# A change to a kernel

A Trainium2 kernel in raw Bass for eight cores. Each change is traced through the code before it is run; then its result is given, and at the end why.

## The inputs

From the reference program:

~~~python
kernel_name = 'mk_rec_standalone_d1_rec_r8_338394'
_drawn_inputs = setup_inputs
def setup_inputs(seed: int=0):
    np.random.seed(seed)
    _w = jnp.asarray
    def _rec_inputs():
        import jax
        import jax.numpy as jnp
        _rk = jax.random.key(seed)
        r_dense_features = -0.000520686 + 1.00062 * jax.random.normal(jax.random.fold_in(_rk, 1), (2048, 512), jnp.float32)
        r_sparse_features = jax.random.randint(jax.random.fold_in(_rk, 2), (26, 2048, 50), 0, 12500, jnp.int32)
        return (r_dense_features, r_sparse_features)
    r_dense_features, r_sparse_features = _rec_inputs()
    def _L0_rec_setup():
        import jax, jax.numpy as jnp
        import numpy as np
        NUM_TABLES = 26
        NUM_EMB = 12500
        EMB_DIM = 64
        DENSE_DIM = 512
        BATCH = 512
        BAG = 50
        HIDDEN_OUT = 512
        def _mlp(x, w1, b1, w2, b2):
            h = jax.nn.relu(x @ w1.T + b1)
            return jax.nn.relu(h @ w2.T + b2)
        key = jax.random.key(seed)
        ks = jax.random.split(key, 12)
        dense_features = jax.random.normal(ks[0], (BATCH, DENSE_DIM), dtype=jnp.float32)
        sparse_features = jax.random.randint(ks[1], (NUM_TABLES, BATCH, BAG), 0, NUM_EMB, dtype=jnp.int64)
        emb_tables = jax.random.normal(ks[2], (NUM_TABLES, NUM_EMB, EMB_DIM), dtype=jnp.float32) * 0.01
        d_w1 = jax.random.normal(ks[3], (DENSE_DIM, DENSE_DIM), dtype=jnp.float32) * (1.0 / np.sqrt(DENSE_DIM))
        d_b1 = jnp.zeros((DENSE_DIM,), dtype=jnp.float32)
        d_w2 = jax.random.normal(ks[4], (EMB_DIM, DENSE_DIM), dtype=jnp.float32) * (1.0 / np.sqrt(DENSE_DIM))
        d_b2 = jnp.zeros((EMB_DIM,), dtype=jnp.float32)
        feat_dim = EMB_DIM * NUM_TABLES + EMB_DIM
        o_w1 = jax.random.normal(ks[5], (HIDDEN_OUT, feat_dim), dtype=jnp.float32) * (1.0 / np.sqrt(feat_dim))
        o_b1 = jnp.zeros((HIDDEN_OUT,), dtype=jnp.float32)
        o_w2 = jax.random.normal(ks[6], (1, HIDDEN_OUT), dtype=jnp.float32) * (1.0 / np.sqrt(HIDDEN_OUT))
        o_b2 = jnp.zeros((1,), dtype=jnp.float32)
        return dict(dense_features=dense_features, sparse_features=sparse_features, emb_tables=emb_tables, d_w1=d_w1, d_b1=d_b1, d_w2=d_w2, d_b2=d_b2, o_w1=o_w1, o_b1=o_b1, o_w2=o_w2, o_b2=o_b2)
    _L0_rec_all = _L0_rec_setup()
    _L0_rec_in = {k: v for k, v in _L0_rec_all.items() if k in ('emb_tables', 'd_w1', 'd_b1', 'd_w2', 'd_b2', 'o_w1', 'o_b1', 'o_w2', 'o_b2')}
    del _L0_rec_all
    return {'r_dense_features': r_dense_features, 'r_sparse_features': r_sparse_features, 'L0_rec_emb_tables': _L0_rec_in['emb_tables'], 'L0_rec_d_w1': _L0_rec_in['d_w1'], 'L0_rec_d_b1': _L0_rec_in['d_b1'], 'L0_rec_d_w2': _L0_rec_in['d_w2'], 'L0_rec_d_b2': _L0_rec_in['d_b2'], 'L0_rec_o_w1': _L0_rec_in['o_w1'], 'L0_rec_o_b1': _L0_rec_in['o_b1'], 'L0_rec_o_w2': _L0_rec_in['o_w2'], 'L0_rec_o_b2': _L0_rec_in['o_b2']}
def setup_inputs(seed=0):
    import zlib
    import numpy as np
    out = dict(_drawn_inputs(seed))
    spreads = {'L0_rec_d_b1': (0.0, 0.1), 'L0_rec_d_b2': (0.0, 0.1), 'L0_rec_o_b1': (0.0, 0.1)}
    factors = {}
    for name, (base, spread) in spreads.items():
        noise = np.random.default_rng([zlib.crc32(name.encode()), seed]).standard_normal(out[name].shape)
        drawn = base * np.exp(spread * noise) if base else spread * noise
        out[name] = jnp.asarray(drawn.astype(out[name].dtype))
    for name, factor in factors.items():
        out[name] = (out[name] * factor).astype(out[name].dtype)
    return out
~~~

## The kernel

This version passes the check below. Lines that stand in the diff are not repeated here, as marked.

~~~python
from contextlib import ExitStack
import numpy as np
import concourse.bass as bass
import concourse.mybir as mybir
P = 128
ALU = mybir.AluOpType
ACT = mybir.ActivationFunctionType
AXX = mybir.AxisListType.X
F32 = mybir.dt.float32
F32R = mybir.dt.float32r
BF16 = mybir.dt.bfloat16
U8 = mybir.dt.uint8
U16 = mybir.dt.uint16
I32 = mybir.dt.int32
CORES = 8
NT, NV, D = 26, 12500, 64
ROWS, BAG = 2048, 50
DI, HID = 512, 512
NB = ROWS // CORES
UNITS = NB // P
GATHERED = 4
NS = NT - GATHERED
LOW = -(-NV // P)
NVP = P * LOW
# ... lines 25 to 34 stand in the diff
K1 = IDX_ROWS + 1
ONES = float(np.uint32(0x3F803F80).view(np.float32))
# ... lines 37 to 90 stand in the diff
    def dram(name, shape, dt=F32, kind="ExternalInput"):
        return nc.dram_tensor(name, shape, dt, kind=kind).ap()
    tables = dram("tables", [NT, NVP, D])
    pair_idx = dram("pair_idx", [NS, IDX_ROWS, PAIRS], I32)
    bag_idx_in = dram("bag_idx", [P, GATHERS * BAG], I32)
    dense_t = dram("dense_t", [DI, NB])
    dw1_t = dram("dw1_t", [DI, DI])
    dw2_t = dram("dw2_t", [DI, D])
    db1 = dram("db1", [P, DI // P])
    db2 = dram("db2", [D, 1])
    ow1_first = dram("ow1_first", [D + 1, HID])
    ow1_counted = dram("ow1_counted", [NS, P, HID])
    ow1_gathered = dram("ow1_gathered", [GATHERED * D, HID])
    ow2_in = dram("ow2", [P, HID])
    ob2_in = dram("ob2", [P, 1])
    out = dram("out", [NB, 1], kind="ExternalOutput")
    with ExitStack() as ctx:
        def sb(name, shape, dt):
            return ctx.enter_context(nc.sbuf_tensor(name, shape, dt))
        def sem(name):
# ... lines 111 to 119 stand in the diff
        iota = sb("iota", [P, P, 2], U16)
        ident = sb("ident", [P, P], F32)
        feat_t = sb("feat_t", [P, W_RING, NB], F32)
        w1 = sb("w1", [P, W_RING, HID], F32)
        w_ends = sb("w_ends", [P, HID], F32)
# ... lines 125 to 131 stand in the diff
        ob2 = sb("ob2_sb", [P, 1], F32)
# ... lines 133 to 139 stand in the diff
        tails_set = sem("tails_set")
        last_tail_set = sem("last_tail_set")
        idx_loaded = sem("idx_loaded")
        digits_set = sem("digits_set")
        block_loaded = [sem(f"block_loaded{i}") for i in range(RAWS)]
        block_rounded = sem("block_rounded")
        block_split = sem("block_split")
        low_hot = sem("low_hot")
        high_hot = sem("high_hot")
# ... lines 149 to 155 stand in the diff
        bag_idx_loaded = sem("bag_idx_loaded")
        base_set = sem("base_set")
# ... lines 158 to 164 stand in the diff
        ones_set = sem("ones_set")
        w_loaded = [sem(f"w_loaded{i}") for i in range(W_RING)]
        first_w_loaded = sem("first_w_loaded")
        last_w_loaded = sem("last_w_loaded")
        first_hidden_added = sem("first_hidden_added")
        hidden_added = sem("hidden_added")
        hidden_ready = sem("hidden_ready")
        final_step = sem("final_step")
# ... lines 173 to 198 stand in the diff
                if t >= 1:
                    sp.wait_ge(digits_set, 2 * t)
                sp.dma_start(idx[0:IDX_ROWS, :], pair_idx[t]).then_inc(idx_loaded, 16)
            def load_block(n):
                t, b = divmod(n, BLOCKS)
                if n >= RAWS:
                    sp.wait_ge(block_split, n - RAWS + 1)
                sp.dma_start(raw[:, n % RAWS, :, :],
                             tables[t].rearrange("(p l) d -> p l d", l=LOW)[:, b * BL:(b + 1) * BL, :]) \
                  .then_inc(block_loaded[n % RAWS], 16)
            def load_weights(n):
                if n < W_RING:
                    sp.wait_ge(dense_product, 5)
                else:
                    sp.wait_ge(hidden_added, n - W_RING + 1)
                kind, i = order[n]
                rows = feature_rows(order[n])
                src = ow1_counted[i] if kind == "counted" else ow1_gathered[D * (i // UNITS):D * (i // UNITS + 1), :]
                sp.dma_start(w1[0:rows, n % W_RING, :], src).then_inc(w_loaded[n % W_RING], 16)
            load_idx(0)
            weights = 0
            for n in range(BLOCKS_ALL):
                while weights < len(order) and n >= BLOCKS and \
                        (weights < W_RING or features[order[weights - W_RING]] + 2 < block_due(n - RAWS) - DVE_LEAD):
                    load_weights(weights)
                    weights += 1
                load_block(n)
                if n % BLOCKS == 1 and n // BLOCKS + 1 < NS:
                    load_idx(n // BLOCKS + 1)
                if n == BLOCKS:
                    sp.wait_ge(dense_product, 5)
                    sp.dma_start(w_ends[0:D + 1, :], ow1_first).then_inc(first_w_loaded, 16)
                    sp.dma_start(ob2[:, :], ob2_in).then_inc(last_w_loaded, 16)
                if n == 2 * BLOCKS:
                    sp.wait_ge(first_hidden_added, 1)
                    sp.dma_start(w_ends[:, :], ow2_in).then_inc(last_w_loaded, 16)
            for n in range(weights, len(order)):
                load_weights(n)
            sp.wait_ge(final_step, 2 * UNITS + 1)
            sp.dma_start(out.rearrange("(k p) a -> p (k a)", p=P), y[:, :], allow_slow_non_contiguous=True) \
              .then_inc(y_stored, 16)
            sp.wait_ge(y_stored, 16)
        @block.gpsimd
        def _(pool):
            pool.dma_start(bag_idx[:, :], bag_idx_in).then_inc(bag_idx_loaded, 16)
# ... lines 244 to 250 stand in the diff
            pool.wait_ge(ones_set, 1)
            pool.memset(ident[:, :], 0.0).then_inc(consts_set, 1)
            pool.wait_ge(consts_set, 1)
            pool.affine_select(out=ident[:, :], in_=ident[:, :], compare_op=ALU.not_equal, fill=1.0,
                               base=0, pattern=[[-1, P]], channel_multiplier=1).then_inc(ident_ready, 1)
            pool.wait_ge(ident_ready, 1)
            pool.iota(base.rearrange("p (t n) -> p t n", t=GATHERED), pattern=[[NVP, GATHERED], [0, UNITS * BAG]],
                      base=NS * NVP, channel_multiplier=0).then_inc(base_set, 1)
            pool.wait_ge(base_set, 1)
            pool.wait_ge(bag_idx_loaded, 16)
            pool.tensor_tensor(bag_idx[:, :], bag_idx[:, :], base, ALU.add).then_inc(rows_ready, 1)
# ... lines 262 to 268 stand in the diff
                    pool.wait_ge(group_added, ADDS * g + max(k, 1))
                for n in range(m * GROUP, (m + 1) * GROUP):
                    j = n % GROUP
                    pool.indirect_dma_start(rows_in[:, m % GROUP_RING, j * D:(j + 1) * D], None, all_rows,
                                            bass.IndirectOffsetOnAxis(ap=bag_idx[:, n:n + 1], axis=0)) \
                        .then_inc(group_landed[m % GROUP_RING], 16)
            for i in range(GROUP_RING):
                pool.wait_ge(group_landed[i], 16 * GROUP * len(range(i, GATHERS * GROUPS, GROUP_RING)))
# ... lines 277 to 317 stand in the diff
                if o >= 2:
                    pe.wait_ge(dense_done, o - 1 if o < 4 else 4)
                for b in range(4):
                    if o < 4:
                        last = pe.matmul(hidden[o % 2][:, 0:NB], dw1[:, b, o * P:(o + 1) * P], x_t[:, b, :],
                                         start=(b == 0), stop=(b == 3))
                    else:
                        last = pe.matmul(hidden[0][0:D, 0:NB], dw2[:, b, :], dense_hid[b], start=(b == 0), stop=(b == 3))
# ... lines 326 to 338 stand in the diff
                rows = feature_rows(f)
                cols = slice(k * P, (k + 1) * P) if f[0] == "counted" else slice(0, P)
                if k == 0 or f[0] == "gathered":
                    pe.wait_ge(w_loaded[n % W_RING], 16 * (n // W_RING + 1))
                    if f[0] == "counted":
                        pe.wait_ge(sums_copied, f[1] + 1)
                    else:
                        pe.wait_ge(gathered_copied, f[1] + 1)
                mm = pe.matmul(hidden[k][:, :], feat_t[0:rows, n % W_RING, cols], w1[0:rows, n % W_RING, :],
                               start=False, stop=(n == len(order) - 1))
                if n == len(order) - 1:
                    mm.then_inc(hidden_ready, 1)
                elif k == UNITS - 1 or f[0] == "gathered":
                    mm.then_inc(hidden_added, 1)
            def first_hidden():
                pe.wait_ge(first_w_loaded, 16)
                pe.wait_ge(ones_set, 1)
                pe.wait_ge(dense_done, 5)
                for k in range(UNITS):
                    mm = pe.matmul(hidden[k][:, :], dense_out[:, k * P:(k + 1) * P], w_ends[0:D + 1, :], start=True, stop=False)
                mm.then_inc(first_hidden_added, 1)
            for step in range(STEPS):
                if step < COUNTED_STEPS:
# ... lines 362 to 372 stand in the diff
                        if hidden_step(f, k) == step:
                            add_hidden(f, k)
        @block.scalar
        def _(act):
            act.dma_start(x_t[:, :, :], dense_t.rearrange("(b p) n -> p b n", p=P)).then_inc(dense_loaded, 16)
            act.dma_start(dw1[:, :, :], dw1_t.rearrange("(b p) o -> p b o", p=P)).then_inc(dense_loaded, 16)
            act.dma_start(dw2[:, :, :], dw2_t.rearrange("(b p) o -> p b o", p=P)).then_inc(dense_loaded, 16)
            act.dma_start(b1[:, :], db1).then_inc(dense_loaded, 16)
            act.dma_start(b2[:, :], db2).then_inc(dense_loaded, 16)
            def dense_layer(o):
                act.wait_ge(dense_product, o + 1)
                if o < 4:
                    dst, src, bias = dense_hid[o], hidden[o % 2][:, 0:NB], b1[:, o:o + 1]
                else:
                    dst, src, bias = dense_out[0:D, :], hidden[0][0:D, 0:NB], b2[:, 0:1]
                act.activation(dst, src, ACT.Relu, bias=bias).then_inc(dense_done, 1)
# ... lines 389 to 432 stand in the diff
            copy_sums(NS - 1)
        @block.vector
        def _(dve):
            rows = slice(0, IDX_ROWS)
            def split_high(t):
                dve.wait_ge(idx_loaded, 16 * (t + 1))
                dve.tensor_scalar(high[rows, t % 2, :], idx[rows, :], 1.0 / LOW, -(LOW - 1) / (2 * LOW),
                                  ALU.mult, ALU.add).then_inc(digits_set, 1)
            def split_low(t):
# ... lines 442 to 471 stand in the diff
                dve.wait_ge(block_rounded, n + 1)
                dve.tensor_tensor(planes[:, n % RING, :, 1, :].bitcast(F32R), raw[:, n % RAWS, :, :], planes[:, n % RING, :, 0, :], ALU.subtract) \
                    .then_inc(block_split, 1)
            def add_group(g, k):
                m = GROUPS * g + k
                if k == 1:
                    dve.wait_ge(group_landed[(m - 1) % GROUP_RING], 16 * GROUP * ((m - 1) // GROUP_RING + 1))
                    if g > 0:
                        dve.wait_ge(gathered_summed, g)
                else:
                    dve.wait_ge(group_added, ADDS * g + k - 1)
# ... lines 483 to 525 stand in the diff
            for k in range(UNITS):
                n = 2 * k
                dve.wait_ge(hidden_ready, k + 1)
                dve.scalar_tensor_tensor(weighted[:, k, :], hidden[k][:, :], 0.0, w_ends[:, :], ALU.max, ALU.mult) \
                    .then_inc(final_step, 1)
                dve.wait_ge(final_step, n + 1)
                dve.tensor_reduce(y[:, k:k + 1], weighted[:, k, :], AXX, ALU.add).then_inc(final_step, 1)
            dve.wait_ge(final_step, 2 * UNITS)
            dve.tensor_scalar(y[:, :], y[:, :], ob2[:, 0:1], 0.0, ALU.add, ALU.max).then_inc(final_step, 1)
    return nc
def kernel(r_dense_features, r_sparse_features, L0_rec_emb_tables, L0_rec_d_w1, L0_rec_d_b1, L0_rec_d_w2, L0_rec_d_b2,
           L0_rec_o_w1, L0_rec_o_b1, L0_rec_o_w2, L0_rec_o_b2):
    from concourse.bass_utils import run_bass_kernel_spmd
    def lay(a):
        return np.ascontiguousarray(np.asarray(a))
    dense, sparse = np.asarray(r_dense_features), np.asarray(r_sparse_features)
    tables = np.zeros((NT, NVP, D), np.float32)
    tables[:, :NV] = np.asarray(L0_rec_emb_tables)
    ow1_t = np.asarray(L0_rec_o_w1).T
    shared = {
        "tables": tables,
        "dw1_t": lay(np.asarray(L0_rec_d_w1).T),
        "dw2_t": lay(np.asarray(L0_rec_d_w2).T),
        "db1": lay(np.asarray(L0_rec_d_b1).reshape(DI // P, P).T),
        "db2": lay(np.asarray(L0_rec_d_b2).reshape(D, 1)),
        "ow1_first": lay(np.concatenate([ow1_t[:D], np.asarray(L0_rec_o_b1).reshape(1, HID)])),
        "ow1_counted": lay(np.concatenate([ow1_t[D:D + NS * D].reshape(NS, D, HID)] * PLANES, axis=1)),
        "ow1_gathered": lay(ow1_t[D + NS * D:]),
        "ow2": lay(np.repeat(np.asarray(L0_rec_o_w2).reshape(1, HID), P, axis=0)),
        "ob2": lay(np.repeat(np.asarray(L0_rec_o_b2).reshape(1, 1), P, axis=0)),
    }
# ... lines 557 to 563 stand in the diff
        bag_idx = mine[NS:].reshape(GATHERED, UNITS, P, BAG).transpose(2, 0, 1, 3).reshape(P, GATHERS * BAG)
        maps.append({**shared, "pair_idx": pair_idx, "bag_idx": lay(bag_idx),
                     "dense_t": lay(dense[c * NB:(c + 1) * NB].T)})
    res = run_bass_kernel_spmd(build(), maps, core_ids=list(range(CORES)))
    return np.concatenate([res.results[c]["out"] for c in range(CORES)], axis=0)
~~~

## The check

Each version is built for the chip and then run in the instruction-level simulator with its race detector on. The run must end, and the outputs must be finite and agree with the reference within bounds. A version can fail by a data race, a semaphore race, a deadlock, NaN or inf, wrong values, a read of memory that it has not written, or a refusal by the build. The simulator fills memory that was never written with NaN and refuses most reads of bytes that still belong to an earlier tile.

## Change 1, to the kernel above

~~~diff
--- before.py
+++ after.py
@@ -25,10 +25,8 @@
 BL = 14
 BLOCKS = LOW // BL
 PLANES = 2
-PARTS = 2
-PART_BLOCKS = (4, 3)
-PART_FIRST = (0, PART_BLOCKS[0])
-PART_ROWS = tuple(n * BL for n in PART_BLOCKS)
+ROW_BLOCK = 7
+ROW_BLOCKS = LOW // ROW_BLOCK
 PAIRS = NB // 2
 HALF = 64
 IDX_ROWS = HALF + BAG
@@ -37,54 +35,53 @@
 SHIFTS = float(np.uint32(0x4B004B00).view(np.float32))
 PAD = 1 << 14
 SECOND = 256.0
-QUARTERS = 4
-QPAIRS = PAIRS // QUARTERS
-CP = 16
-STRIDE = 64
-QCHUNKS = QPAIRS // CP
-PCHUNKS = QUARTERS * QCHUNKS
-TCHUNKS = PARTS * PCHUNKS
-ROUNDS = PARTS * QUARTERS
+CP = 8
+CC = 2 * CP
+CHUNKS = PAIRS // CP
+STRIDE = 128
 SLOTS = 2
-HIGHS = 4
-LOWS = 2
+HALF_CHUNKS = 2
+HPAIRS = HALF_CHUNKS * CP
+ROUNDS = CHUNKS // HALF_CHUNKS
+HIGHS = 5
+DENSE_HIGHS = 2
+LOWS = 3
 RAWS = 4
 RING = 4
 LATE = 1
-SPREAD = PCHUNKS - LATE
-ACT_LEAD = 6
-DVE_LEAD = 2
-HIGH_ROUNDS = (-2, 0, 2, 3)
+ACT_LEAD = 5
+DVE_LEAD = 3
+HIGH_LEAD = 1
 DENSE_STEPS = (2, 3, 4, 5, 7)
 GATHERS = GATHERED * UNITS
-GROUP = 10
+GROUP = 5
 GROUPS = BAG // GROUP
-GROUP_RING = 4
-HALVED = GROUP // 2
-DENSE_GROUP = 3
+GROUP_RING = 6
+DENSE_GROUPS = 2
 ADDS = GROUPS - 1
-ADD_ROUNDS = 4
+ADD_ROUNDS = 2
+UNIT_STEPS = CHUNKS // 2
 TURN_STEP = 2
 W_RING = 2
-assert LOW == BLOCKS * BL and sum(PART_BLOCKS) == BLOCKS and NB % P == 0 and 2 * D == P and max(PART_ROWS) <= STRIDE \
-    and BAG % GROUP == 0 and ADDS * ADD_ROUNDS <= ROUNDS * ((NS - 1) // GATHERS)
-COUNTED_STEPS = NS * TCHUNKS
-STEPS = COUNTED_STEPS + PCHUNKS + 1
-def sums_start(g):
-    return PCHUNKS * (g + 1) + LATE
+assert LOW == BLOCKS * BL == ROW_BLOCKS * ROW_BLOCK and NB % P == 0 and 2 * D == P and BL == 2 * ROW_BLOCK \
+    and LOW <= STRIDE and ROW_BLOCKS == CHUNKS - 2 and BAG % GROUP == 0
+GATHERS = GATHERED * UNITS
+COUNTED_STEPS = NS * CHUNKS
+STEPS = COUNTED_STEPS + LATE + ROW_BLOCKS + 1
+def place(k):
+    return (k + ROW_BLOCKS) % CHUNKS
 def block_due(n):
     t, b = divmod(n, BLOCKS)
-    part = 1 if b >= PART_FIRST[1] else 0
-    return sums_start(PARTS * t + part) + SPREAD * (b - PART_FIRST[part]) // PART_BLOCKS[part]
-def gathered_table(g):
-    return -(-(NS - 1) * (g + 1) // GATHERS)
+    return CHUNKS * (t + 1) + LATE + BL // ROW_BLOCK * b
+def unit_step(g):
+    return UNIT_STEPS * (2 * (NS - 1) * (g + 1) // GATHERS)
 def schedule():
     features = {}
     for t in range(NS - 1):
-        features["counted", t] = TCHUNKS * (t + 2)
+        features["counted", t] = CHUNKS * (t + 2)
     features["counted", NS - 1] = STEPS - 1
     for g in range(GATHERS):
-        features["gathered", g] = TCHUNKS * gathered_table(g) + PCHUNKS
+        features["gathered", g] = unit_step(g) + TURN_STEP + 4
     return features, sorted(features, key=features.get)
 def build():
     nc = bass.Bass("TRN2", target_bir_lowering=False)
@@ -111,9 +108,9 @@
             return ctx.enter_context(nc.semaphore(name))
         raw = sb("raw", [P, RAWS, BL, D], F32)
         planes = sb("planes", [P, RING, BL, PLANES, D], F32)
-        counts = [sb(f"counts{i}", [P, PART_ROWS[i], NB], F32) for i in range(PARTS)]
-        hot_high = sb("hot_high", [P, HIGHS, QPAIRS // 2, P, 2], BF16)
-        hot_low = sb("hot_low", [P, LOWS, QPAIRS * max(PART_ROWS)], BF16)
+        counts = sb("counts", [P, CHUNKS, ROW_BLOCK, CHUNKS, CC], F32)
+        hot_high = sb("hot_high", [P, HIGHS, HPAIRS // 2, P, 2], BF16)
+        hot_low = sb("hot_low", [P, LOWS, HPAIRS // 2, LOW, 2], BF16)
         idx = sb("idx", [P, PAIRS], I32)
         high = sb("high", [P, 2, PAIRS], U16)
         low = sb("low", [P, 2, PAIRS], U16)
@@ -125,7 +122,7 @@
         bag_idx = sb("bag_idx_sb", [P, GATHERS * BAG], I32)
         rows_in = sb("rows_in", [P, GROUP_RING, GROUP * D], F32)
         bag_part = sb("bag_part", [P, GROUP * D], F32)
-        base = rows_in[:, 0, 0:GATHERS * BAG].bitcast(I32)
+        base = rows_in[:, :, :].rearrange("p r d -> p (r d)")[:, 0:GATHERS * BAG].bitcast(I32)
         dense_out = sb("dense_out", [D + 1, NB], F32)
         b1 = sb("b1", [P, DI // P], F32)
         b2 = sb("b2", [D, 1], F32)
@@ -133,7 +130,8 @@
         y = sb("y", [P, UNITS], F32)
         slots = ctx.enter_context(nc.psum_tensor("slots", [P, SLOTS, CP * STRIDE], F32))
         hidden = [ctx.enter_context(nc.psum_tensor(f"hidden{k}", [P, 512], F32)) for k in range(UNITS)]
-        acc = [ctx.enter_context(nc.psum_tensor(f"acc{i}", [P, 512], F32)) for i in range(2)]
+        acc = ctx.enter_context(nc.psum_tensor("acc", [P, 512], F32))
+        turned = ctx.enter_context(nc.psum_tensor("turned", [P, 512], F32))
         consts_set = sem("consts_set")
         iota_ready = sem("iota_ready")
         ident_ready = sem("ident_ready")
@@ -149,7 +147,7 @@
         weighted_second = sem("weighted_second")
         slot_filled = sem("slot_filled")
         slot_emptied = sem("slot_emptied")
-        block_summed = sem("block_summed")
+        rows_summed = sem("rows_summed")
         sums_copied = sem("sums_copied")
         gathered_summed = sem("gathered_summed")
         gathered_copied = sem("gathered_copied")
@@ -158,7 +156,6 @@
         rows_ready = sem("rows_ready")
         group_landed = [sem(f"group_landed{i}") for i in range(GROUP_RING)]
         group_added = sem("group_added")
-        bag_halved = sem("bag_halved")
         dense_loaded = sem("dense_loaded")
         dense_product = sem("dense_product")
         dense_done = sem("dense_done")
@@ -173,26 +170,29 @@
         y_stored = sem("y_stored")
         x_t = w1[:, :, :].rearrange("p a o -> p (a o)").rearrange("p (b n) -> p b n", b=4)
         dense_hid = [feat_t[:, 0, :], feat_t[:, 1, :]] + \
-            [rows_in[:, DENSE_GROUP, 0:NB], rows_in[:, DENSE_GROUP, NB:2 * NB]]
+            [rows_in[:, GROUP_RING - 2 + i, 0:NB] for i in range(2)]
         dw2 = w_ends[:, 0:4 * D].rearrange("p (b o) -> p b o", b=4)
-        dw1 = hot_high[:, HIGHS - 1, :, :, :].rearrange("p b c e -> p (b c e)").bitcast(F32).rearrange("p (b o) -> p b o", b=4)
+        dw1 = hot_high[:, HIGHS - DENSE_HIGHS:HIGHS, :, :, :].rearrange("p a b c e -> p (a b c e)").bitcast(F32) \
+            .rearrange("p (b o) -> p b o", b=4)
         weighted = hot_high[:, :, :, :, :].rearrange("p a b c e -> p (a b c e)").bitcast(F32)[:, 0:UNITS * HID] \
             .rearrange("p (k o) -> p k o", k=UNITS)
         block = ctx.enter_context(nc.Block())
         BLOCKS_ALL = NS * BLOCKS
         features, order = schedule()
         place_of = {f: n for n, f in enumerate(order)}
-        def low_slot(r):
-            rows = PART_ROWS[r // QUARTERS % PARTS]
-            return hot_low[:, r % LOWS, 0:QPAIRS * rows].rearrange("p (b l e) -> p b l e", l=rows, e=2)
+        def stored(t, k):
+            if t % 2 == 0:
+                return counts[:, 0:ROW_BLOCKS, :, place(k), :]
+            return counts[:, place(k), :, 0:ROW_BLOCKS, :].rearrange("p r a n -> p a r n")
+        def counted_row(t, a, r):
+            return counts[:, a, r, :, :] if t % 2 == 0 else counts[:, :, r, a, :]
         def feature_rows(f):
             return PLANES * D if f[0] == "counted" else D
         def hidden_step(f, k):
             if f[0] == "gathered":
                 return features[f] if f[1] % UNITS == k else None
             return min(features[f] + k, STEPS - 1)
-        def gathered_bank(g):
-            return acc[gathered_table(g) % 2][0:D, NB:NB + P]
+        gathered_bank = turned[0:D, 0:P]
         @block.sync
         def _(sp):
             def load_idx(t):
@@ -244,7 +244,7 @@
             pool.iota(iota[:, :, :], pattern=[[1, P], [0, 2]], base=0, channel_multiplier=0).then_inc(iota_ready, 1)
             pool.wait_ge(iota_ready, 1)
             tails = hot_high[96:P, :, :, :, :].rearrange("p a b c e -> p a (b c e)").bitcast(F32)
-            for i in range(HIGHS - 1):
+            for i in range(HIGHS - DENSE_HIGHS):
                 pool.memset(tails[:, i, :], ONES).then_inc(tails_set, 1)
                 pool.wait_ge(tails_set, i + 1)
             pool.memset(dense_out[D:D + 1, :], 1.0).then_inc(ones_set, 1)
@@ -262,7 +262,7 @@
             pool.wait_ge(rows_ready, 1)
             all_rows = tables.rearrange("t v d -> (t v) d")
             for m in range(GATHERS * GROUPS):
-                if m == DENSE_GROUP:
+                if m == GROUP_RING - DENSE_GROUPS:
                     pool.wait_ge(dense_done, 5)
                 if m >= GROUP_RING:
                     g, k = divmod(m - GROUP_RING, GROUPS)
@@ -277,41 +277,31 @@
         @block.tensor
         def _(pe):
             def count_chunk(step):
-                t, c = divmod(step, TCHUNKS)
-                part, c = divmod(c, PCHUNKS)
-                q = QUARTERS * t + c // QCHUNKS
-                r = step // QCHUNKS
-                if step % QCHUNKS == 0:
-                    pe.wait_ge(high_hot, q + 1)
+                r = step // HALF_CHUNKS
+                if step % HALF_CHUNKS == 0:
+                    pe.wait_ge(high_hot, r + 1)
                     pe.wait_ge(weighted_second, r + 1)
                 if step >= SLOTS:
                     pe.wait_ge(slot_emptied, step - SLOTS + 1)
                 for i in range(CP):
-                    pair = CP * (step % QCHUNKS) + i
-                    last = pe.matmul(slots[:, step % SLOTS, i * STRIDE:i * STRIDE + PART_ROWS[part]],
-                                     hot_high[0:K1, q % HIGHS, pair // 2, :, pair % 2],
-                                     low_slot(r)[0:K1, pair // 2, :, pair % 2], start=True, stop=True)
+                    pair = CP * (step % HALF_CHUNKS) + i
+                    last = pe.matmul(slots[:, step % SLOTS, i * STRIDE:i * STRIDE + LOW],
+                                     hot_high[0:K1, r % HIGHS, pair // 2, :, pair % 2],
+                                     hot_low[0:K1, r % LOWS, pair // 2, :, pair % 2], start=True, stop=True)
                 last.then_inc(slot_filled, 1)
-            def sum_rows(g, lo, hi):
-                t, part = divmod(g, PARTS)
-                for n in range(lo, hi):
-                    row = PART_FIRST[part] * BL + n
-                    b = BLOCKS * t + row // BL
-                    if n == 0:
-                        pe.wait_ge(slot_emptied, PCHUNKS * (g + 1))
-                    if row == 0 and t >= 2:
-                        pe.wait_ge(sums_copied, t - 1)
-                    if row % BL == 0:
-                        pe.wait_ge(block_split, b + 1)
-                    mm = pe.matmul(acc[t % 2][:, 0:NB], planes[:, b % RING, row % BL, :, :].rearrange("p s d -> p (s d)").bitcast(F32R),
-                                   counts[part][:, n, :].bitcast(F32R), start=(row == 0), stop=(row == LOW - 1))
-                    if row % BL == BL - 1:
-                        mm.then_inc(block_summed, 1)
-            def sums_at(step):
-                g, i = divmod(step - LATE, PCHUNKS)
-                if 1 <= g <= PARTS * NS and i < SPREAD:
-                    rows = PART_ROWS[(g - 1) % PARTS]
-                    sum_rows(g - 1, rows * i // SPREAD, rows * (i + 1) // SPREAD)
+            def sum_rows(t, a):
+                if a == 0:
+                    pe.wait_ge(slot_emptied, CHUNKS * (t + 1))
+                    if t >= 1:
+                        pe.wait_ge(sums_copied, t)
+                n = BLOCKS * t + a * ROW_BLOCK // BL
+                if a * ROW_BLOCK % BL == 0:
+                    pe.wait_ge(block_split, n + 1)
+                for r in range(ROW_BLOCK):
+                    row = a * ROW_BLOCK + r
+                    mm = pe.matmul(acc[:, 0:NB], planes[:, n % RING, row % BL, :, :].rearrange("p s d -> p (s d)").bitcast(F32R),
+                                   counted_row(t, a, r).bitcast(F32R), start=(row == 0), stop=(row == LOW - 1))
+                mm.then_inc(rows_summed, 1)
             def dense_product_of(o):
                 if o == 0:
                     pe.wait_ge(dense_loaded, 16 * 5)
@@ -326,13 +316,12 @@
                 last.then_inc(dense_product, 1)
             def turn_gathered(g):
                 pe.wait_ge(ident_ready, 1)
-                pe.wait_ge(bag_halved, g + 1)
-                pe.wait_ge(sums_copied, gathered_table(g) - 1)
+                pe.wait_ge(group_added, ADDS * (g + 1))
                 if g > 0:
                     pe.wait_ge(gathered_copied, g)
-                for j in range(HALVED):
-                    mm = pe.matmul(gathered_bank(g), bag_part[:, j * D:(j + 1) * D], ident[:, :],
-                                   start=(j == 0), stop=(j == HALVED - 1))
+                for j in range(GROUP):
+                    mm = pe.matmul(gathered_bank, bag_part[:, j * D:(j + 1) * D], ident[:, :],
+                                   start=(j == 0), stop=(j == GROUP - 1))
                 mm.then_inc(gathered_summed, 1)
             def add_hidden(f, k):
                 n = place_of[f]
@@ -362,11 +351,13 @@
                     count_chunk(step)
                 if step in DENSE_STEPS:
                     dense_product_of(DENSE_STEPS.index(step))
-                if step == DENSE_STEPS[4] + PCHUNKS:
+                if step == DENSE_STEPS[4] + ROUNDS:
                     first_hidden()
-                sums_at(step)
+                t, a = divmod(step - LATE, CHUNKS)
+                if t >= 1 and a < ROW_BLOCKS:
+                    sum_rows(t - 1, a)
                 for g in range(GATHERS):
-                    if step == TCHUNKS * gathered_table(g) + TURN_STEP:
+                    if step == unit_step(g) + TURN_STEP:
                         turn_gathered(g)
                 for f in order:
                     for k in range(UNITS):
@@ -389,44 +380,43 @@
             def round_block(n):
                 act.wait_ge(block_loaded[n % RAWS], 16 * (n // RAWS + 1))
                 if n >= RING:
-                    act.wait_ge(block_summed, n - RING + 1)
+                    act.wait_ge(rows_summed, BL // ROW_BLOCK * (n - RING + 1))
                 act.activation(planes[:, n % RING, :, 0, :].bitcast(F32R), raw[:, n % RAWS, :, :], ACT.Copy) \
                     .then_inc(block_rounded, 1)
             def features_free(f):
                 if place_of[f] >= W_RING:
                     act.wait_ge(hidden_added, place_of[f] - W_RING + 1)
             def copy_sums(t):
-                act.wait_ge(block_summed, BLOCKS * (t + 1))
+                act.wait_ge(rows_summed, ROW_BLOCKS * (t + 1))
                 features_free(("counted", t))
-                act.activation(feat_t[:, place_of["counted", t] % W_RING, :], acc[t % 2][:, 0:NB], ACT.Copy) \
+                act.activation(feat_t[:, place_of["counted", t] % W_RING, :], acc[:, 0:NB], ACT.Copy) \
                     .then_inc(sums_copied, 1)
             def copy_gathered(g):
                 act.wait_ge(gathered_summed, g + 1)
                 features_free(("gathered", g))
-                act.activation(feat_t[0:D, place_of["gathered", g] % W_RING, 0:P], gathered_bank(g), ACT.Copy) \
+                act.activation(feat_t[0:D, place_of["gathered", g] % W_RING, 0:P], gathered_bank, ACT.Copy) \
                     .then_inc(gathered_copied, 1)
             def take_counts(step):
-                t, c = divmod(step, TCHUNKS)
-                part, c = divmod(c, PCHUNKS)
-                rows = PART_ROWS[part]
+                t, k = divmod(step, CHUNKS)
                 act.wait_ge(slot_filled, step + 1)
-                if t >= 1 and c == 0:
-                    act.wait_ge(block_summed, BLOCKS * (t - 1) + sum(PART_BLOCKS[:part + 1]))
-                src = slots[:, step % SLOTS, :].bitcast(U8).rearrange("p (i l s) -> p l i s", i=CP, s=4)[:, 0:rows, :, 0:2]
-                dst = counts[part][:, :, 2 * CP * c:2 * CP * (c + 1)].bitcast(F32R).rearrange("p l (i s) -> p l i s", s=2)
-                act.activation(dst, src, ACT.Copy).then_inc(slot_emptied, 1)
+                if t >= 1 and place(k) < ROW_BLOCKS:
+                    act.wait_ge(rows_summed, ROW_BLOCKS * (t - 1) + place(k) + 1)
+                src = slots[:, step % SLOTS, :].bitcast(U8).rearrange("p (i l s) -> p l i s", i=CP, s=4)[:, 0:LOW, :, 0:2] \
+                    .rearrange("p (a r) i s -> p a r i s", r=ROW_BLOCK)
+                act.activation(stored(t, k).bitcast(F32R).rearrange("p a r (i s) -> p a r i s", s=2), src, ACT.Copy) \
+                    .then_inc(slot_emptied, 1)
             blocks = 0
             for i in range(COUNTED_STEPS):
-                while blocks < BLOCKS_ALL and (block_due(blocks) <= i + ACT_LEAD):
+                while blocks < BLOCKS_ALL and block_due(blocks) <= i + ACT_LEAD:
                     round_block(blocks)
                     blocks += 1
                 take_counts(i)
                 if i - 1 in DENSE_STEPS:
                     dense_layer(DENSE_STEPS.index(i - 1))
-                if i % TCHUNKS == PCHUNKS and i >= TCHUNKS:
-                    copy_sums(i // TCHUNKS - 1)
+                if i % CHUNKS == LATE + ROW_BLOCKS and i >= CHUNKS:
+                    copy_sums(i // CHUNKS - 1)
                 for g in range(GATHERS):
-                    if i == TCHUNKS * gathered_table(g) + TURN_STEP + 2:
+                    if i == unit_step(g) + TURN_STEP + 2:
                         copy_gathered(g)
             for n in range(blocks, BLOCKS_ALL):
                 round_block(n)
@@ -442,30 +432,27 @@
                 dve.wait_ge(digits_set, 2 * t + 1)
                 dve.scalar_tensor_tensor(low[rows, t % 2, :], high[rows, t % 2, :], -float(LOW), idx[rows, :],
                                          ALU.mult, ALU.add).then_inc(digits_set, 1)
-            def compare(dst, first, size, digit, t, q):
-                shape = [IDX_ROWS, QPAIRS // 2, size, 2]
-                a = iota[rows, first:first + size, :].unsqueeze(1).to_broadcast(shape)
-                b = digit[rows, t % 2, q * QPAIRS:(q + 1) * QPAIRS].rearrange("p (b e) -> p b e", e=2) \
+            def compare(dst, size, digit, r):
+                t, h = divmod(r, ROUNDS)
+                shape = [IDX_ROWS, HPAIRS // 2, size, 2]
+                a = iota[rows, 0:size, :].unsqueeze(1).to_broadcast(shape)
+                b = digit[rows, t % 2, h * HPAIRS:(h + 1) * HPAIRS].rearrange("p (b e) -> p b e", e=2) \
                     .unsqueeze(2).to_broadcast(shape)
                 return dve.tensor_tensor(dst, a, b, ALU.is_equal)
-            def high_one_hots(n):
-                t, q = divmod(n, QUARTERS)
-                if q == 0:
-                    dve.wait_ge(digits_set, 2 * t + 1)
-                if n >= HIGHS:
-                    u, p = divmod(n - HIGHS, QUARTERS)
-                    dve.wait_ge(slot_filled, TCHUNKS * u + PCHUNKS * (PARTS - 1) + QCHUNKS * (p + 1))
-                compare(hot_high[rows, n % HIGHS, :, :, :], 0, P, high, t, q).then_inc(high_hot, 1)
+            def high_one_hots(r):
+                if r % ROUNDS == 0:
+                    dve.wait_ge(digits_set, 2 * (r // ROUNDS) + 1)
+                if r >= HIGHS:
+                    dve.wait_ge(slot_filled, HALF_CHUNKS * (r - HIGHS + 1))
+                compare(hot_high[rows, r % HIGHS, :, :, :], P, high, r).then_inc(high_hot, 1)
             def low_one_hots(r):
-                g, q = divmod(r, QUARTERS)
-                t, part = divmod(g, PARTS)
                 if r % ROUNDS == 0:
-                    dve.wait_ge(digits_set, 2 * t + 2)
+                    dve.wait_ge(digits_set, 2 * (r // ROUNDS) + 2)
                 if r >= LOWS:
-                    dve.wait_ge(slot_filled, QCHUNKS * (r - LOWS + 1))
-                compare(low_slot(r)[rows], PART_FIRST[part] * BL, PART_ROWS[part], low, t, q).then_inc(low_hot, 1)
+                    dve.wait_ge(slot_filled, HALF_CHUNKS * (r - LOWS + 1))
+                compare(hot_low[rows, r % LOWS, :, :, :], LOW, low, r).then_inc(low_hot, 1)
             def weight_second(r):
-                second = hot_low[HALF:IDX_ROWS, r % LOWS, 0:QPAIRS * PART_ROWS[r // QUARTERS % PARTS]]
+                second = hot_low[HALF:IDX_ROWS, r % LOWS, :, :, :].rearrange("p b l e -> p (b l e)")
                 dve.wait_ge(low_hot, r + 1)
                 dve.tensor_scalar(second, second, SECOND, None, ALU.mult).then_inc(weighted_second, 1)
             def take_rest(n):
@@ -483,43 +470,38 @@
                 dve.wait_ge(group_landed[m % GROUP_RING], 16 * GROUP * (m // GROUP_RING + 1))
                 before = rows_in[:, (m - 1) % GROUP_RING, :] if k == 1 else bag_part[:, :]
                 dve.tensor_tensor(bag_part[:, :], before, rows_in[:, m % GROUP_RING, :], ALU.add).then_inc(group_added, 1)
-            def halve_bag(g):
-                dve.wait_ge(group_added, ADDS * (g + 1))
-                dve.tensor_tensor(bag_part[:, 0:HALVED * D], bag_part[:, 0:HALVED * D], bag_part[:, HALVED * D:GROUP * D], ALU.add) \
-                    .then_inc(bag_halved, 1)
-            dve.memset(hot_low[96:P, :, :].rearrange("p a b -> p (a b)").bitcast(F32), SHIFTS)
+            dve.memset(hot_low[96:P, :, :, :, :].rearrange("p a b l e -> p (a b l e)").bitcast(F32), SHIFTS)
             split_high(0)
             split_low(0)
             dve.wait_ge(iota_ready, 1)
-            quarters, blocks = 0, 0
+            highs, blocks = 0, 0
             for r in range(NS * ROUNDS):
                 t, i = divmod(r, ROUNDS)
                 if i == 3 and t + 1 < NS:
                     split_high(t + 1)
-                while quarters < NS * QUARTERS and max(HIGH_ROUNDS[quarters % QUARTERS] + ROUNDS * (quarters // QUARTERS), min(quarters, 1)) <= r:
-                    if quarters < HIGHS - 1:
-                        dve.wait_ge(tails_set, quarters + 1)
-                    if quarters == HIGHS - 1:
-                        dve.wait_ge(dense_product, 4)
-                        dve.memset(hot_high[96:P, quarters, :, :, :].rearrange("p b c e -> p (b c e)").bitcast(F32), ONES) \
+                while highs < NS * ROUNDS and highs <= r + min(r, HIGH_LEAD):
+                    if highs < HIGHS - DENSE_HIGHS:
+                        dve.wait_ge(tails_set, highs + 1)
+                    elif highs < HIGHS:
+                        if highs == HIGHS - DENSE_HIGHS:
+                            dve.wait_ge(dense_product, 4)
+                        dve.memset(hot_high[96:P, highs, :, :, :].rearrange("p b c e -> p (b c e)").bitcast(F32), ONES) \
                             .then_inc(last_tail_set, 1)
-                        dve.wait_ge(last_tail_set, 1)
-                    high_one_hots(quarters)
-                    quarters += 1
+                        dve.wait_ge(last_tail_set, highs - (HIGHS - DENSE_HIGHS) + 1)
+                    high_one_hots(highs)
+                    highs += 1
                 low_one_hots(r)
                 if i == 3 and t + 1 < NS:
                     split_low(t + 1)
-                while blocks < BLOCKS_ALL and block_due(blocks) <= QCHUNKS * r + DVE_LEAD:
+                while blocks < BLOCKS_ALL and block_due(blocks) <= HALF_CHUNKS * r + DVE_LEAD:
                     take_rest(blocks)
                     blocks += 1
                 weight_second(r)
                 for g in range(GATHERS):
-                    last = ROUNDS * gathered_table(g) - 1
+                    last = unit_step(g) // HALF_CHUNKS
                     for k in range(1, GROUPS):
                         if r == last - ADD_ROUNDS * (GROUPS - 1 - k):
                             add_group(g, k)
-                    if r == last:
-                        halve_bag(g)
             for n in range(blocks, BLOCKS_ALL):
                 take_rest(n)
             dve.wait_ge(last_w_loaded, 16 * 2)
@@ -557,7 +539,8 @@
     maps = []
     for c in range(CORES):
         mine = sparse[:, c * NB:(c + 1) * NB, :]
-        bags = mine[:NS].reshape(NS, PAIRS, 2, BAG).transpose(2, 0, 3, 1)
+        order = np.concatenate([np.arange(CP * place(k), CP * (place(k) + 1)) for k in range(CHUNKS)])
+        bags = mine[:NS].reshape(NS, PAIRS, 2, BAG)[:, order].transpose(2, 0, 3, 1)
         pair_idx = np.full((NS, IDX_ROWS, PAIRS), PAD, np.int32)
         pair_idx[:, 0:BAG] = bags[0]
         pair_idx[:, HALF:IDX_ROWS] = bags[1]
~~~

### Trace

1. Hunks in order.
   - Constants: LOW = 98, ROW_BLOCK = 7, ROW_BLOCKS = 14, CP = 8, CC = 16, CHUNKS = 16, STRIDE = 128, HALF_CHUNKS = 2, HPAIRS = 16, ROUNDS = 8, HIGHS = 5, DENSE_HIGHS = 2, LOWS = 3, HIGH_LEAD = 1, GROUP = 5, GROUP_RING = 6; `DENSE_STEPS` stays (2, 3, 4, 5, 7).
   - Schedule: `place`, `block_due`, `unit_step`, `features`.
   - SBUF: one `counts` buffer; new shapes for `hot_high`, `hot_low`, `rows_in`, `bag_part`; `base` spans ring slots.
   - PSUM: `acc` one bank, `turned` one bank.
   - Semaphores: `block_summed` becomes `rows_summed`; `bag_halved` goes.
   - Views: `dense_hid`, `dw1` over `hot_high` slots 3 and 4, `stored`, `counted_row`, `gathered_bank`.
   - Pool: tails for 3 slots, `dense_done` wait at m = 4.
   - PE: `count_chunk`, `sum_rows`, `turn_gathered`, `first_hidden` at step 15.
   - ACT: waits on `rows_summed`, `take_counts` with `stored`, copy steps.
   - DVE: `compare`, the high and low one-hots, the `highs` loop, `add_group` timing, `halve_bag` removed.
   - Host: pair order permuted by `place`.

2. SBUF space in bytes per partition: counts 16·7·16·16·4 = 114688; planes 28672; raw 14336; hot_high 5·8·128·2·2 = 20480; hot_low 3·8·98·2·2 = 9408; idx, high, low, iota and ident: idx 512, high 256, low 256, iota 512, ident 512, together 2048; feat_t 2048; w1 4096; w_ends 2048; bag_idx 1600; rows_in 7680; bag_part 1280; dense_out 1024; small ones under 200. The sum is about 209600. The Trainium skill's SBUF page gives about 208 KiB usable. It fits. PSUM: slots 2·4096 bytes = 4 banks, hidden 2, acc 1, turned 1: 8 banks exactly.

3. Slot writes: `i * STRIDE` with STRIDE 128 and width 98 puts four outputs in each 2 KiB bank, none crossing. Each is a start/stop single matmul, so cleared bits hurt nothing.

4. Does the shared `counts` lose data? Place(k) is 14, 15, 0, ..., 13. Odd table t writes `counts[:, place(k), :, 0:ROW_BLOCKS, :]`, which held row block a = place(k) of the even table. For k = 2 and t = 1 the wait is `rows_summed` ≥ 14·0 + 0 + 1, and PE increments once per a in `sum_rows`. k = 15 waits for 14. Blocks 14 and 15 are outside any even row read (a < 14). An even table's write at `[0:14, :, place(k)]` takes what the odd table read as `counts[:, :, r, a, :]`, with the same wait. The first writes of a table (k = 0, 1) touch only bytes of table t-2, and the preceding k = 15 wait covers all of its rows. Closed. The host's `order` puts pairs CP·place(k) in chunk k, so columns come back in natural order.

5. `take_counts` shapes: source a 14, r 7, i 8, s 2; destination the same. In the odd case a steps 16 and r steps 256, and (i s) is contiguous. Element orders match.

6. `rows_in`: `base` needs 400 words, slots 0 and part of 1 (320 words each). The gathers follow `rows_ready`. `dense_hid` sits in slots 4 and 5, guarded at m = 4 by `dense_done` ≥ 5. Closed.

7. `dw1` covers slots 3 and 4: 2·4096 bytes = 2048 fp32 = 4·512, as needed. DVE guards it with `if highs == HIGHS - DENSE_HIGHS: dve.wait_ge(dense_product, 4)`. Can PE reach dense_product 4 in time? Run the loop `while highs < NS * ROUNDS and highs <= r + min(r, HIGH_LEAD)`:
   - r = 0: bound 0, so highs 0. Then `low_one_hots(0)`, `weight_second(0)`: weighted_second = 1.
   - r = 1: bound 2, so highs 1 and 2, which gives high_hot = 3. Then weighted_second = 2.
   - r = 2: bound 3, so highs 3 comes first, with HIGHS - DENSE_HIGHS = 3. DVE waits for dense_product ≥ 4 before `low_one_hots(2)` and `weight_second(2)`.

8. The PE side. `last.then_inc(dense_product, 1)` runs once per `dense_product_of`, at steps 2, 3, 4, 5 for o = 0..3.
   - Steps 0 and 1 need r = 0: weighted_second ≥ 1, met.
   - Steps 2 and 3 need weighted_second ≥ 2, met. dense_product rises to 2 here.
   - Step 4: `count_chunk(4)` has r = 2 and step % 2 == 0, so it waits for high_hot ≥ 3 (met) and `pe.wait_ge(weighted_second, r + 1)` = 3.
   Only `weight_second(2)` can supply the third increment, and DVE is stopped in front of it. The fourth dense product is due at step 5, behind PE's step 4 wait. Each waits for the other.

9. Could another path break the cycle? `count_chunk(step)` stands before the dense call in a step. Even with the order swapped, step 4 would give only dense_product = 3. ACT's `dense_layer` increments `dense_done`, not `dense_product`. The wait is on one in-order DVE stream, so nothing later can pass it. In the kernel before the change, HIGH_ROUNDS put the fourth quarter at r = 3, after `weight_second(2)`, so PE could run steps 4 and 5; the new bound moves that wait one round earlier.

10. Remaining places, briefly. `memset` and `last_tail_set`: highs 3 waits for 1, highs 4 for 2, consistent. `unit_step(0)` = 8·(42 // 8) = 40; adds run at r = 4, 6, ..., 20, the turn at 42, the copy at 44, the hidden add at 46: ordered. `add_group` for g = 1 starts at r = 24 behind `gathered_summed` ≥ 1. `copy_sums` at i % 16 == 15 follows `sum_rows` a = 13 at offset 14, and the next table's `sums_copied` wait protects the single `acc`. None of these is reached before step 4.

11. Forecast: the cycle in steps 7 and 8 holds on every schedule and is met in the first table. DVE stops at r = 2 on dense_product ≥ 4 with the value at 2, and PE stops at step 4 on weighted_second ≥ 3 with the value at 2. ACT, Pool and SP then run dry behind them. No certain race or refusal was found ahead of it. The remaining doubt is whether the builder accepts the three-dimensional moving operand of `counted_row` and the four free dimensions of the `take_counts` operands, which the printed lines do not settle. The expected result is a deadlock.

Verdict before the run: it deadlocks (chance of passing: 2 in 100).

### Result

The version deadlocked.

~~~text
DeadlockException: Deadlock detected!
simulate(): machine quiescent with 5 timeline(s) still parked — deadlock:
  Core 0: PE waits for DVE, DVE waits for PE.
  Core 0: PE is stuck at I-1416 (EventSemaphore, just before kernel.py:288): weighted_second (Sem115) is 2 and must be >= 3. DVE I-9032 (TensorScalarPtr, kernel.py:457) would add 1, but comes 6 instructions after I-9026, where DVE is stuck; 173 more instructions would add to it.
  Core 0: DVE is stuck at I-9026 (EventSemaphore, just before kernel.py:488): dense_product (Sem133) is 2 and must be >= 4. PE I-1430 (Matmult, kernel.py:312) would add 1, but comes 14 instructions after I-1416, where PE is stuck; 2 more instructions would add to it.
  Core 0: ACT is stuck at I-7460 (EventSemaphore, just before kernel.py:406): slot_filled (Sem116) is 4 and must be >= 5. PE I-1425 (Matmult, kernel.py:288) would add 1, but comes 9 instructions after I-1416, where PE is stuck; 347 more instructions would add to it.
  Core 0: SP is stuck at I-53 (EventSemaphore, just before kernel.py:206): block_split (Sem112) is 0 and must be >= 1. DVE I-9074 (TensorTensor, kernel.py:460) would add 1, but comes 48 instructions after I-9026, where DVE is stuck; 153 more instructions would add to it.
  Core 0: PL is stuck at I-525 (EventSemaphore, just before kernel.py:272): dense_done (Sem134) is 1 and must be >= 5. ACT I-7463 (Activation, kernel.py:379) would add 1, but comes 3 instructions after I-7460, where ACT is stuck; 3 more instructions would add to it.
~~~

## Trying a fix

Steps 7 and 8 found this cycle: DVE waits for `dense_product` 4 (at 2), PE for `weighted_second` 3 (at 2). Slot 3 is to be refilled at round 3. Two later cycles, from `block_due` at `CHUNKS * (t + 1)`, are to be cut by a later `first_hidden` and an earlier `load_idx`.

~~~diff
--- before.py
+++ after.py
@@ -224,5 +224,5 @@
                     weights += 1
                 load_block(n)
-                if n % BLOCKS == 1 and n // BLOCKS + 1 < NS:
+                if n % BLOCKS == 0 and n // BLOCKS + 1 < NS:
                     load_idx(n // BLOCKS + 1)
                 if n == BLOCKS:
@@ -352,5 +352,5 @@
                 if step in DENSE_STEPS:
                     dense_product_of(DENSE_STEPS.index(step))
-                if step == DENSE_STEPS[4] + ROUNDS:
+                if step == CHUNKS + ROUNDS:
                     first_hidden()
                 t, a = divmod(step - LATE, CHUNKS)
@@ -480,5 +480,5 @@
                 if i == 3 and t + 1 < NS:
                     split_high(t + 1)
-                while highs < NS * ROUNDS and highs <= r + min(r, HIGH_LEAD):
+                while highs < NS * ROUNDS and highs <= r + min(r // (HIGHS - DENSE_HIGHS), HIGH_LEAD):
                     if highs < HIGHS - DENSE_HIGHS:
                         dve.wait_ge(tails_set, highs + 1)
~~~

Round 2 now reaches `weight_second(2)`, so PE passes step 5. Block 7 needs split 4, which ACT permits at step 18; `first_hidden` at 24 follows that and precedes the add at 32. Split 5 came at round 11, behind `split_high(2)`; the index load now needs only split 4, from round 10. No space is added. The risk is a race or wrong value in the unexecuted `counts` layout. Chance of passing: 82 in 100.

The patched version passed the check.

The check passed with all three hunks together, so no cycle is left in the simulated run. The `load_idx` hunk in SP's stream and the `first_hidden` hunk in PE's stream were never tested alone, and the patched version was not run on a chip. The patch cures the fault. It gives up the one-round lead of the high one-hots at rounds 1 and 2, for slots 2 and 3, and keeps it from round 3 on; `first_hidden` moves from step 15 to 24. The word "unexecuted" for the `counts` layout is too wide: ACT had finished four `take_counts` calls in the first run; the reads and the odd tables' writes had not run.

## Why change 1 failed

A wait that one in-order engine meets must be suppliable by work that does not depend on anything behind that wait. DVE's `dve.wait_ge(dense_product, 4)` broke this rule because `highs <= r + min(r, HIGH_LEAD)` brought it ahead of `weight_second(2)`. Before the change, `HIGH_ROUNDS` placed the guarded slot at r = 3, after that call. The order follows from blocking waits, so a chip would hang too (not run).

The same rule covers the two later cycles, which are recounted from the code and were not seen in a run. A load queued in SP's stream behind `load_block(n)` is available only once block `n - RAWS` is split. `first_hidden` at step 15 stood before the PE steps that let ACT reach i = 18, and `split_high(2)` stood before the split that its own index load waited for. The earlier `sums_start` made block 3 due at 14 and block 4 at 17, soon enough for both; the new `block_due` gives 23 and 25.

The trace in hindsight. The forecast was right, and steps 7 and 8 decided it.

Step 2 is false in "high 256, low 256" and "together 2048": `high` and `low` are [P, 2, 128] in two-byte elements, 512 bytes each, and the five buffers are together 2560. All buffers then total 209952 bytes, still under about 208 KiB.

Step 11's operand doubts are settled: the program was built, and the patched version passed with the values right.

The trace missed both later cycles in SP's order. The patched version removes them by the later `first_hidden` and the earlier `load_idx`.

To carry over. When a change moves a buffer's first reuse to an earlier round, recount for each engine which steps can run before that guard's wait. After finding one cycle, also follow loads queued behind ring waits whose release times the change moved later.
